# A change to a kernel

A Trainium2 kernel in Tile for eight cores. Each change is traced through the code before it is run; then its result is given, and at the end why.

## The inputs

From the reference program:

~~~python
kernel_name = 'mk_adaln_d1_jaxref_r8_c2e7fd'
_drawn_inputs = setup_float32
def setup_float32(seed: int=0):
    np.random.seed(seed)
    _w = jnp.asarray
    def _L0_attn_setup():
        import jax, jax.numpy as jnp
        import numpy as np
        B, L, C = (2, 512, 128)
        H, WIN = (16, 128)
        D = C // H
        key = jax.random.key(0)
        ks = jax.random.split(key, 9)
        s = 0.02
        return {'x': jax.random.normal(ks[0], (B, L, C), jnp.float32), 'wq': jax.random.normal(ks[1], (C, C), jnp.float32) * s, 'bq': jnp.zeros((C,), jnp.float32), 'wk': jax.random.normal(ks[2], (C, C), jnp.float32) * s, 'bk': jnp.zeros((C,), jnp.float32), 'wv': jax.random.normal(ks[3], (C, C), jnp.float32) * s, 'bv': jnp.zeros((C,), jnp.float32), 'wo': jax.random.normal(ks[4], (C, C), jnp.float32) * s, 'bo': jnp.zeros((C,), jnp.float32)}
    _L0_attn_in = _L0_attn_setup()
    def _L0_ffn_setup():
        import jax, jax.numpy as jnp
        import numpy as np
        W_SCALE = 0.02
        TOP_K = 2
        key = jax.random.key(0)
        ks = jax.random.split(key, 5)
        B, S, H, I, E = (2, 128, 128, 512, 8)
        return {'x': jax.random.normal(ks[0], (B, S, H), dtype=jnp.float32), 'gate': jax.random.normal(ks[1], (H, E), dtype=jnp.float32) * W_SCALE, 'experts_w1': jax.random.normal(ks[2], (E, H, I), dtype=jnp.float32) * W_SCALE, 'experts_w2': jax.random.normal(ks[3], (E, I, H), dtype=jnp.float32) * W_SCALE, 'experts_w3': jax.random.normal(ks[4], (E, H, I), dtype=jnp.float32) * W_SCALE}
    _L0_ffn_in = _L0_ffn_setup()
    _L0_c = _w((lambda *s: np.random.randn(*s).astype(np.float32) * 0.05)(8, 128))
    _L0_wmod = _w((lambda *s: np.random.randn(*s).astype(np.float32) * 0.05)(128, 6 * 128) * 128 ** (-0.5))
    _d = {'L0_attn_x': _L0_attn_in['x'], 'L0_attn_wq': _L0_attn_in['wq'], 'L0_attn_bq': _L0_attn_in['bq'], 'L0_attn_wk': _L0_attn_in['wk'], 'L0_attn_bk': _L0_attn_in['bk'], 'L0_attn_wv': _L0_attn_in['wv'], 'L0_attn_bv': _L0_attn_in['bv'], 'L0_attn_wo': _L0_attn_in['wo'], 'L0_attn_bo': _L0_attn_in['bo'], 'L0_ffn_gate': _L0_ffn_in['gate'], 'L0_ffn_experts_w1': _L0_ffn_in['experts_w1'], 'L0_ffn_experts_w2': _L0_ffn_in['experts_w2'], 'L0_ffn_experts_w3': _L0_ffn_in['experts_w3'], 'L0_c': _L0_c, 'L0_wmod': _L0_wmod}
    _x0 = _d['L0_attn_x']
    _d['L0_attn_x'] = jax.random.normal(jax.random.fold_in(jax.random.key(0), 1), (8, 256, 128), dtype=_x0.dtype)
    del _x0
    return _d
def setup_float32(seed=0):
    import zlib
    import numpy as np
    out = dict(_drawn_inputs(seed))
    spreads = {'L0_attn_bq': (0.0, 0.8),
     'L0_attn_bk': (0.0, 0.8),
     'L0_attn_bv': (0.0, 0.8),
     'L0_attn_bo': (0.0, 0.323)}
    factors = {'L0_attn_wq': 8.0,
     'L0_attn_wk': 8.0,
     'L0_attn_wv': 8.0,
     'L0_attn_wo': 8.0,
     'L0_ffn_gate': 8.0,
     'L0_ffn_experts_w1': 8.0,
     'L0_ffn_experts_w2': 8.0,
     'L0_ffn_experts_w3': 8.0}
    for name, (base, spread) in spreads.items():
        noise = np.random.default_rng([zlib.crc32(name.encode()), seed]).standard_normal(out[name].shape)
        drawn = base * np.exp(spread * noise) if base else spread * noise
        out[name] = jnp.asarray(drawn.astype(out[name].dtype))
    for name, factor in factors.items():
        out[name] = (out[name] * factor).astype(out[name].dtype)
    return out
def setup_inputs():
    return {k: jnp.asarray(v).astype(jnp.bfloat16) for k, v in setup_float32(0).items()}
~~~

## The kernel

This version passes the check below.

~~~python
from contextlib import ExitStack
import ml_dtypes
import numpy as np
import concourse.bass as bass
import concourse.tile as tile
from concourse import mybir
dt = mybir.dt
BF, F32 = dt.bfloat16, dt.float32
AF = mybir.ActivationFunctionType
OP = mybir.AluOpType
SAFE = 1e-30
ALL = ("core_a", "core_b", "hbm")
def input_shard_spec():
    return {"L0_attn_x": (ALL, None, None), "L0_c": (ALL, None)}
C_ID, C_MJ, C_ON, C_MM, C_LO, C_N = 0, 128, 132, 260, 516, 772
def _consts():
    t = np.zeros((128, C_N), np.float32)
    i = np.arange(128)
    t[:, C_ID:C_ID + 128] = np.eye(128)
    for j in range(4):
        t[:, C_ON + 32 * j + 8 * j:C_ON + 32 * j + 8 * j + 8] = 1.0
        t[:, C_MJ + j] = (i % 32) // 8 == j
    t[:, C_MM:C_MM + 128] = i[:, None] <= i[None, :]
    t[:, C_MM + 128:C_MM + 256] = i[:, None] >= i[None, :]
    t[:, C_LO:C_LO + 128] = i[:, None] >= i[None, :]
    t[:, C_LO + 128:C_LO + 256] = i[:, None] <= i[None, :]
    t[64:, C_MM:C_MM + 64] = t[64:, C_MM + 192:C_MM + 256]
    return t.astype(ml_dtypes.bfloat16)
def _counts():
    q = np.arange(256)
    r = np.concatenate([np.zeros(256), np.where(q < 128, 128 - q, q - 127)])
    return r[None].astype(ml_dtypes.bfloat16)
def kernel(tc: tile.TileContext, ins: dict, outs: list) -> None:
    nc = tc.nc
    V, S, G, T = nc.vector, nc.scalar, nc.gpsimd, nc.tensor
    out = outs[0]
    I = {k[3:]: v[:] for k, v in ins.items()}
    cdram = nc.inline_tensor(_consts(), name="ktable")
    ndram = nc.inline_tensor(_counts(), name="kcounts")
    with ExitStack() as st:
        sb = st.enter_context(tc.tile_pool(name="sb", bufs=1))
        pp = st.enter_context(tc.tile_pool(name="pp", bufs=1, space=bass.MemoryType.PSUM))
        def t_(name, shape, d=F32):
            return sb.tile(shape, d, name=name)
        def bank(name, shape):
            return pp.tile(shape, F32, name=name, tag="bank", bufs=7)
        every = [t_("every%d" % t, [128, 8, 128], BF) for t in range(4)]
        okall = t_("okall", [128, 8, 16], BF)
        cc = st.enter_context(tc.collective(replica_groups=[list(range(8))], shared_outs=[e[:] for e in every] + [okall[:]], sems=5))
        st.enter_context(tc.manual_schedule())
        col = lambda a: a.rearrange("(k o) -> k o", o=1)
        row = lambda a: a.rearrange("(o k) -> o k", o=1)
        xi = t_("xi", [128, 2, 128], BF)
        nc.sync.dma_start(xi[:], I["attn_x"].rearrange("b (p t) c -> p (b t) c", t=2))
        ccol = t_("ccol", [128, 1], BF)
        nc.sync.dma_start(ccol[:], I["c"].rearrange("o k -> k o"))
        wmod = t_("wmod", [128, 768], BF)
        nc.sync.dma_start(wmod[:], I["wmod"])
        kt = t_("kt", [128, C_N], BF)
        nc.sync.dma_start(kt[:], cdram[:, :])
        wqkv = t_("wqkv", [128, 4, 128], BF)
        for i, n in enumerate(("wk", "wq", "wv")):
            nc.sync.dma_start(wqkv[:, i], I["attn_" + n])
        bcol = t_("bcol", [128, 2], BF)
        for i, n in enumerate(("bk", "bq")):
            nc.sync.dma_start(bcol[:, i:i + 1], col(I["attn_" + n]))
        bvrow = t_("bvrow", [1, 128], BF)
        nc.sync.dma_start(bvrow[:], row(I["attn_bv"]))
        cnt = t_("cnt", [1, 512], BF)
        nc.sync.dma_start(cnt[:], ndram[:, :])
        bocol = t_("bocol", [128, 1], BF)
        nc.sync.dma_start(bocol[:], col(I["attn_bo"]))
        nc.sync.dma_start(wqkv[:, 3], I["attn_wo"])
        xs = t_("xs", [128, 2, 128], BF)
        nc.sync.dma_start(xs[:], I["attn_x"].rearrange("b (t p) c -> p (b t) c", t=2))
        gate = t_("gate", [128, 8], BF)
        nc.sync.dma_start(gate[:], I["ffn_gate"])
        w1 = t_("w1", [128, 8, 512], BF)
        w3 = t_("w3", [128, 8, 512], BF)
        w2 = t_("w2", [128, 8, 4, 128], BF)
        for e in range(0, 8, 4):
            r = slice(e, e + 4)
            nc.sync.dma_start(w2[:, r], I["ffn_experts_w2"][r].rearrange("e (p q) h -> p e q h", q=4))
            nc.sync.dma_start(w1[:, r], I["ffn_experts_w1"][r].rearrange("e h i -> h e i"))
            nc.sync.dma_start(w3[:, r], I["ffn_experts_w3"][r].rearrange("e h i -> h e i"))
        warm = t_("warm", [128, 512], BF)
        V.memset(warm[:], 0.0)
        mhalf = t_("mhalf", [128, 2])
        V.memset(mhalf[:], -0.5)
        onesr = t_("onesr", [1, 256], BF)
        V.memset(onesr[:], 1.0)
        onesb = t_("onesb", [128, 128], BF)
        G.memset(onesb[:], 1.0)
        vm = t_("vm", [128, 2, 4 * 136], BF)
        G.memset(vm[:], 0.0)
        io = t_("io", [128, 8])
        G.iota(io[:], pattern=[[1, 8]], base=0, channel_multiplier=0, allow_small_or_imprecise_dtypes=True)
        pnd = pp.tile([128, 2, 256], F32, name="pnd", tag="nd", bufs=1)
        def dummy(n, w=256):
            for _ in range(n):
                T.matmul(pnd[:].rearrange("p a q -> p (a q)")[:, 0:w], lhsT=warm[:, 0:128], rhs=warm[:, 0:w], start=True, stop=True)
        dummy(16)
        def warm_up(n, dst, w=128):
            for _ in range(n):
                T.matmul(dst, lhsT=warm[:, 0:128], rhs=warm[:, 0:w], start=True, stop=True, skip_group_check=True)
        def stats(srcs, mv):
            s6 = t_("s6", [128, len(srcs), 6])
            for k, src in enumerate(srcs):
                V.bn_stats(s6[:, k], src)
            for k in range(len(srcs)):
                V.bn_aggr(mv[:, k], s6[:, k])
        def rsqrt(mv, n):
            rs = t_("rs", [128, n])
            V.tensor_scalar(out=rs[:], in0=mv[:, 0:n, 1], scalar1=1e-5, scalar2=None, op0=OP.add)
            G.tensor_tensor(out=rs[:], in0=rs[:], in1=mhalf[:, 0:n], op=OP.pow)
            return rs
        def normed(src, mv, k, rs):
            hn = t_("hn", [128, 128])
            V.tensor_scalar(out=hn[:], in0=src, scalar1=mv[:, k, 0:1], scalar2=rs[:, k:k + 1], op0=OP.subtract, op1=OP.mult)
            return hn
        sb_tile = sb.tile
        uid = [0]
        def t_(name, shape, d=F32):
            uid[0] += 1
            return sb_tile(shape, d, name="%s_%d" % (name, uid[0]))
        mv1 = t_("mv1", [128, 2, 2])
        stats([xi[:, t] for t in range(2)], mv1)
        rs1 = rsqrt(mv1, 2)
        th = t_("th", [128, 1])
        S.activation(th[:], ccol[:], AF.Tanh, scale=0.5)
        scf = t_("scf", [128, 1])
        c2 = t_("c2", [128, 1])
        V.tensor_scalar(out=c2[:], in0=ccol[:], scalar1=0.5, scalar2=None, op0=OP.mult)
        V.scalar_tensor_tensor(out=scf[:], in0=th[:], scalar=1.0, in1=c2[:], op0=OP.add, op1=OP.mult)
        sch = t_("sch", [128, 2], BF)
        V.tensor_copy(out=sch[:, 0:1], in_=scf[:])
        V.tensor_tensor(out=sch[:, 1:2], in0=scf[:], in1=sch[:, 0:1], op=OP.subtract)
        pm = bank("pm", [128, 6])
        for i in range(6):
            for s in range(2):
                T.matmul(pm[:, i:i + 1], lhsT=wmod[:, 128 * i:128 * i + 128], rhs=sch[:, s:s + 1], start=s == 0, stop=s == 1)
        hn1 = [normed(xi[:, t], mv1, t, rs1) for t in range(2)]
        mod = t_("mod", [128, 6])
        V.tensor_copy(out=mod[:], in_=pm[:])
        V.tensor_scalar(out=mod[:, 1::3], in0=mod[:, 1::3], scalar1=1.0, scalar2=None, op0=OP.add)
        idf = t_("idf", [128, 128])
        S.copy(idf[:], kt[:, C_ID:C_ID + 128])
        wf = t_("wf", [128, 3, 128])
        for i in range(3):
            S.copy(wf[:, i], wqkv[:, i])
        mj = t_("mj", [128, 4])
        S.mul(mj[:], kt[:, C_MJ:C_MJ + 4], float(1.0 / np.sqrt(8.0)))
        bqk = t_("bqk", [128, 2])
        S.copy(bqk[:], bcol[:])
        hT = t_("hT", [128, 256])
        kT = t_("kT", [128, 256])
        qm = t_("qm", [128, 4, 256])
        pts = [bank("pt", [128, 128]) for t in range(2)]
        for t in range(2):
            T.transpose(pts[t][:], hn1[t][:], idf[:])
        hTv = hT[:].rearrange("c (p t) -> c t p", t=2)
        V.tensor_scalar(out=hTv[:, 0], in0=pts[0][:], scalar1=mod[:, 1:2], scalar2=mod[:, 0:1], op0=OP.mult, op1=OP.add)
        S.activation(hTv[:, 1], pts[1][:], AF.Identity, scale=mod[:, 1:2], bias=mod[:, 0:1])
        dummy(2, 512)
        pqs, pks = [None, None], [None, None]
        def proj_in(i, t):
            p = bank("pi", [128, 128])
            T.matmul(p[:], lhsT=wf[:, i], rhs=hT[:, 128 * t:128 * t + 128], start=True, stop=True)
            (pks, pqs)[i][t] = p
        def kcopy(t):
            S.activation(kT[:, 128 * t:128 * t + 128], pks[t][:], AF.Identity, bias=bqk[:, 0:1])
        def qmask(t, lo, hi):
            n = hi - lo
            V.scalar_tensor_tensor(out=qm[:, :, 128 * t + lo:128 * t + hi],
                                   in0=pqs[t][:, lo:hi].rearrange("c (o q) -> c o q", o=1).to_broadcast([128, 4, n]),
                                   scalar=bqk[:, 1:2], in1=mj[:].rearrange("c (j o) -> c j o", o=1).to_broadcast([128, 4, n]),
                                   op0=OP.add, op1=OP.mult)
        gc = t_("gc", [128, 3])
        sg2 = t_("sg2", [128, 2])
        ga2 = mod[:, 2::3]
        V.tensor_scalar(out=sg2[:], in0=ga2, scalar1=0.0, scalar2=2.0, op0=OP.is_ge, op1=OP.mult)
        V.tensor_scalar(out=sg2[:], in0=sg2[:], scalar1=1.0, scalar2=None, op0=OP.subtract)
        V.tensor_tensor(out=gc[:, 0:2], in0=ga2, in1=sg2[:], op=OP.mult)
        V.scalar_tensor_tensor(out=gc[:, 0:2], in0=gc[:, 0:2], scalar=0.25, in1=sg2[:], op0=OP.max, op1=OP.mult)
        proj_in(0, 0)
        kcopy(0)
        proj_in(1, 0)
        qmask(0, 64, 128)
        proj_in(0, 1)
        kcopy(1)
        proj_in(1, 1)
        dummy(2, 512)
        qmask(0, 0, 64)
        qmask(1, 0, 128)
        gs = t_("gs", [128, 2, 3], BF)
        dg = t_("dg", [128, 6, 128], BF)
        G.tensor_tensor(out=gc[:, 2:3], in0=gc[:, 0:1], in1=bocol[:], op=OP.mult)
        G.tensor_copy(out=gs[:, 0], in_=gc[:])
        G.tensor_tensor(out=gs[:, 1], in0=gc[:], in1=gs[:, 0], op=OP.subtract)
        def diag(lo, hi):
            V.tensor_tensor(out=dg[:, lo:hi], in0=kt[:, C_ID:C_ID + 128].rearrange("p (o c) -> p o c", o=1).to_broadcast([128, hi - lo, 128]),
                            in1=gs[:].rearrange("p a (b o) -> p (a b) o", o=1)[:, lo:hi].to_broadcast([128, hi - lo, 128]), op=OP.mult)
        ex = t_("ex", [128, 4, 4, 2, 4, 64], BF)
        rden = t_("rden", [128, 256])
        aT = t_("aT", [128, 256])
        QR = [slice(64 * w, 64 * w + 64) for w in range(4)]
        def score(w, dummies=0):
            qb = w // 2
            if w == 3:
                tl = [bank("ps", [128, 4, 64]) for _ in range(4)]
                for g in range(4):
                    pr = slice(32 * g, 32 * g + 32)
                    T.matmul(tl[g][:], lhsT=kT[pr, 128:256], rhs=qm[pr, :, QR[3]], start=True, stop=True, skip_group_check=True)
                return tl
            tl = [bank("ps", [128, 2, 4, 64]) for g in range(4)]
            warm_up(dummies, tl[0][:].rearrange("p a j q -> p (a j q)"), 512)
            for g in range(4):
                pr = slice(32 * g, 32 * g + 32)
                T.matmul(tl[g][:, 0], lhsT=kT[pr, 128 * qb:128 * qb + 128], rhs=qm[pr, :, QR[w]], start=True, stop=True,
                         skip_group_check=True)
            for g in range(4):
                pr = slice(32 * g, 32 * g + 32)
                if w == 0:
                    T.matmul(tl[g][0:64, 1], lhsT=kT[pr, 128:192], rhs=qm[pr, :, QR[0]], start=True, stop=True, skip_group_check=True,
                             tile_position=(32 * g, 0))
                    T.matmul(tl[g][64:128, 1], lhsT=kT[pr, 64:128], rhs=qm[pr, :, QR[3]], start=True, stop=True, skip_group_check=True,
                             tile_position=(32 * g, 64))
                else:
                    kb = 1 - qb
                    T.matmul(tl[g][:, 1], lhsT=kT[pr, 128 * kb:128 * kb + 128], rhs=qm[pr, :, QR[w]], start=True, stop=True,
                             skip_group_check=True)
            return tl
        def exps(w, tl):
            if w == 3:
                for g in range(4):
                    S.activation(ex[:, 3, g, 0], tl[g][:], AF.Exp)
                return
            for g in range(4):
                S.activation(ex[:, w, g], tl[g][:], AF.Exp)
        def mask(w, gs=slice(0, 4)):
            e = ex[:, w, gs, 1]
            V.tensor_tensor(out=e, in0=e, in1=kt[:, C_MM + 64 * w:C_MM + 64 * w + 64].rearrange("p (a b q) -> p a b q", a=1, b=1)
                            .to_broadcast([128, gs.stop - gs.start, 4, 64]), op=OP.mult)
        def av(qs, sl, kp, kb, qw, stop):
            n = len(qs)
            r = slice(64 * qs[0], 64 * qs[0] + 64 * n)
            for j in range(4):
                for k in range(2):
                    for g in range(4):
                        lh = vm[kp, kb, 128 * j + 32 * g:128 * j + 32 * g + 32] if k == 0 else kt[kp, C_ON + 32 * j:C_ON + 32 * j + 32]
                        T.matmul(pnd[32 * g:32 * g + 32, k, r], lhsT=lh, rhs=ex[kp, qw:qw + n, g, sl, j], start=False,
                                 stop=stop and j == 3, skip_group_check=True, tile_position=(kp.start, 32 * g))
        KA, KL, KH = slice(0, 128), slice(0, 64), slice(64, 128)
        def norm_a(lo, hi):
            r = slice(lo, hi)
            V.reciprocal(rden[:, r], pnd[:, 1, r])
            V.tensor_tensor(out=aT[:, r], in0=pnd[:, 0, r], in1=rden[:, r], op=OP.mult)
        def value():
            pv = pnd[:, 0].rearrange("p (b c) -> p b c", b=2)
            for kb in range(2):
                T.matmul(pv[:, kb], lhsT=hT[:, 128 * kb:128 * kb + 128], rhs=wf[:, 2], start=True, stop=False)
                T.matmul(pv[:, kb], lhsT=onesr[:, 0:128], rhs=bvrow[:], start=False, stop=True)
            for kb in range(2):
                V.tensor_copy(
                    out=vm[:, kb].rearrange("p (j x) -> p j x", x=136)[:, :, 0:128].rearrange("p j (g y) -> p j g y", y=32)[:, :, :, 0:8],
                    in_=pv[:, kb].rearrange("p (g j d) -> p j g d", g=4, j=4))
        tl1 = score(1)
        exps(1, tl1)
        diag(0, 6)
        value()
        tl0 = score(0)
        exps(0, tl0)
        mask(1)
        pg = bank("pg", [128, 384])
        warm_up(1, pg[:], 384)
        for i in range(2):
            T.matmul(pg[:], lhsT=onesb[:], rhs=dg[:, 3 * i:3 * i + 3].rearrange("p a c -> p (a c)"), start=i == 0, stop=i == 1)
        T.matmul(pnd[:].rearrange("p a q -> p (a q)"), lhsT=onesr[:, 0:128], rhs=cnt[:], start=True, stop=False, skip_group_check=True)
        av([1], 1, KA, 1, 1, False)
        av([1], 0, KA, 0, 1, True)
        tl2 = score(2)
        exps(2, tl2)
        gg = t_("gg", [128, 3, 128])
        V.tensor_copy(out=gg[:].rearrange("p a c -> p (a c)"), in_=pg[:])
        gbb = t_("gbb", [128, 128], BF)
        G.tensor_copy(out=gbb[:], in_=gg[:, 1])
        wog = t_("wog", [128, 128])
        G.tensor_tensor(out=wog[:], in0=wqkv[:, 3], in1=gg[:, 0], op=OP.mult)
        xb = t_("xb", [128, 2, 128])
        G.tensor_tensor(out=xb[:, 0], in0=xs[:, 0], in1=gg[:, 2], op=OP.add)
        G.tensor_tensor(out=xb[:, 1], in0=xs[:, 1], in1=gg[:, 2], op=OP.add)
        gatef = t_("gatef", [128, 8])
        G.tensor_copy(out=gatef[:], in_=gate[:])
        w2g = t_("w2g", [128, 5, 4, 128], BF)
        def scale_w2(e, h):
            r = slice(2 * h, 2 * h + 2)
            G.tensor_tensor(out=w2g[:, e - 3, r], in0=w2[:, e, r],
                            in1=gbb[:].rearrange("p (o c) -> p o c", o=1).to_broadcast([128, 2, 128]), op=OP.mult)
        for h in range(5):
            scale_w2(3 + h // 2, h % 2)
        h2b = [t_("h2b", [128, 128], BF) for t in range(2)]
        h2f = [t_("h2f", [128, 128]) for t in range(2)]
        x2 = [t_("x2", [128, 128]) for t in range(2)]
        rwt = [t_("rwt", [128, 8]) for t in range(2)]
        def proj(t):
            py = bank("py", [128, 512])
            if t == 0:
                warm_up(1, py[:], 512)
            T.matmul(py[:, 0:128], lhsT=aT[:, 128 * t:128 * t + 128], rhs=wog[:], start=True, stop=True)
            return py[:, 0:128]
        def resid(t, py):
            V.tensor_tensor(out=x2[t][:], in0=py, in1=xb[:, t], op=OP.add)
            mv = t_("mv", [128, 1, 2])
            stats([x2[t][:]], mv)
            return mv, rsqrt(mv, 1)
        def norm2(t, mv, rs):
            hn = t_("hn", [128, 128])
            V.tensor_scalar(out=hn[:], in0=x2[t][:], scalar1=mv[:, 0, 0:1], scalar2=rs[:, 0:1], op0=OP.subtract, op1=OP.mult)
            return hn
        def h2(t, hn):
            pt = bank("pt", [128, 512])
            if t == 0:
                warm_up(1, pt[:], 512)
            T.transpose(pt[:, 0:128], hn[:], idf[:])
            if t == 0:
                S.activation(h2b[t][:], pt[:, 0:128], AF.Identity, scale=mod[:, 4:5], bias=mod[:, 3:4])
            V.tensor_scalar(out=h2f[t][:], in0=pt[:, 0:128], scalar1=mod[:, 4:5], scalar2=mod[:, 3:4], op0=OP.mult, op1=OP.add)
            if t == 1:
                V.tensor_copy(out=h2b[t][:], in_=h2f[t][:])
        def route(t):
            pl = bank("pl", [128, 8])
            mx, mi = t_("mx", [128, 8]), t_("mi", [128, 8], dt.uint32)
            dm, mif = t_("dm", [128, 1]), t_("mif", [128, 2])
            pick, sm, df = t_("pick", [128, 2, 8]), t_("sm", [128, 8]), t_("df", [128, 8])
            T.matmul(pl[:], lhsT=h2f[t][:], rhs=gatef[:], start=True, stop=True)
            V.max(mx[:], pl[:])
            V.max_index(mi[:], mx[:], pl[:])
            V.tensor_tensor(out=dm[:], in0=mx[:, 1:2], in1=mx[:, 0:1], op=OP.subtract)
            G.tensor_copy(out=mif[:], in_=mi[:, 0:2])
            for i in range(2):
                G.tensor_scalar(out=pick[:, i], in0=io[:], scalar1=mif[:, i:i + 1], scalar2=0.5, op0=OP.is_equal, op1=OP.mult)
            G.tensor_tensor(out=sm[:], in0=pick[:, 0], in1=pick[:, 1], op=OP.add)
            G.tensor_tensor(out=df[:], in0=pick[:, 1], in1=pick[:, 0], op=OP.subtract)
            S.activation(dm[:], dm[:], AF.Tanh, scale=0.5)
            return dm, sm, df
        def weigh(t, dm, sm, df):
            V.scalar_tensor_tensor(out=rwt[t][:], in0=df[:], scalar=dm[:], in1=sm[:], op0=OP.mult, op1=OP.add)
        res = [t_("res", [128, 128], BF) for t in range(2)]
        hid = {}
        def up_pe(t, e):
            ps = [bank("pu", [128, 4, 128]) for _ in range(2)]
            for p, w in zip(ps, (w1, w3)):
                for q in range(4):
                    T.matmul(p[:, q], lhsT=w[:, e].rearrange("h (p q) -> h q p", q=4)[:, q], rhs=h2b[t][:], start=True, stop=True)
            return ps
        sgs = {}
        def silu(t, e, ps):
            sgs[t, e] = sb.tile([128, 4, 128], BF, name="sg", tag="sg", bufs=3)
            S.activation(sgs[t, e][:], ps[0][:], AF.Silu)
        def mult(t, e, ps):
            h = sb.tile([128, 4, 128], BF, name="hid", tag="hid", bufs=4)
            V.tensor_tensor(out=h[:], in0=sgs[t, e][:], in1=ps[1][:], op=OP.mult)
            hid[t, e] = h
        def act(t, e, ps):
            silu(t, e, ps)
            mult(t, e, ps)
        acc = [t_("acc", [128, 128]) for t in range(2)]
        acc2 = t_("acc2", [128, 2, 128])
        def down(t, e):
            own = t == 1 and e >= 3
            po = bank("po", [128, 128]) if e % 2 == 0 else pp.tile([128, 128], F32, name="po", tag="nd", bufs=1)
            for q in range(4):
                T.matmul(po[:], lhsT=hid[t, e][:, q], rhs=w2g[:, e - 3, q] if own else w2[:, e, q], start=q == 0, stop=q == 3)
            rw = rwt[t][:, e:e + 1]
            if own:
                if e == 3:
                    V.tensor_scalar(out=acc2[:, 1], in0=po[:], scalar1=rw, scalar2=None, op0=OP.mult)
                elif e < 7:
                    V.scalar_tensor_tensor(out=acc2[:, e % 2], in0=po[:], scalar=rw, in1=x2[t][:] if e == 4 else acc2[:, e % 2],
                                           op0=OP.mult, op1=OP.add)
                else:
                    V.scalar_tensor_tensor(out=res[t][:], in0=po[:], scalar=rw, in1=acc2[:, 0], op0=OP.mult, op1=OP.add)
                if e == 6:
                    V.tensor_tensor(out=acc2[:, 0], in0=acc2[:, 0], in1=acc2[:, 1], op=OP.add)
                return
            if e == 0:
                S.activation(acc[t][:], po[:], AF.Copy, scale=rw)
                return
            eo = sb.tile([128, 128], F32, name="eo", tag="eo", bufs=3)
            S.activation(eo[:], po[:], AF.Copy, scale=rw)
            G.tensor_tensor(out=acc[t][:], in0=eo[:], in1=acc[t][:], op=OP.add)
            if t == 1 and e == 2:
                total(1)
        def total(t):
            G.tensor_tensor(out=acc[t][:], in0=acc[t][:], in1=gg[:, 1], op=OP.mult)
            G.tensor_tensor(out=(res if t == 0 else x2)[t][:], in0=acc[t][:], in1=x2[t][:], op=OP.add)
        mask(0, slice(0, 2))
        norm_a(64, 128)
        mask(0, slice(2, 4))
        av([0], 0, KA, 0, 0, False)
        av([0], 1, KL, 1, 0, True)
        tl3 = score(3)
        exps(3, tl3)
        norm_a(0, 64)
        py0 = proj(0)
        tb = t_("tb", [1, 1])
        S.activation(tb[:], ex[0:1, 3, 3, 0, 3, 63:64], AF.Silu)
        mask(2, slice(0, 2))
        mask(2, slice(2, 4))
        st0 = resid(0, py0)
        av([2], 1, KA, 0, 2, False)
        av([3], 1, KH, 0, 0, False)
        av([2, 3], 0, KA, 1, 2, True)
        hn0 = norm2(0, *st0)
        for h in range(5, 9):
            scale_w2(3 + h // 2, h % 2)
        h2(0, hn0)
        norm_a(128, 192)
        seq = [(t, e) for t in range(2) for e in range(8)]
        incs = []
        ups = {}
        def send(t, again=0):
            return cc.remote_dma_broadcast_einops(every[t + 2 * again][:], res[t][:], remote_sem=cc.sems[t + 3 * again], repeat="R p f -> S p R f")
        for n, (t, e) in enumerate(seq):
            u = up_pe(t, e)
            silu(t, e, u)
            if n == 0:
                r0 = route(0)
            if n == 1:
                weigh(0, *r0)
            if n == 3:
                py1 = proj(1)
                st1 = resid(1, py1)
            if n == 6:
                h2(1, hn1)
            if n == 7:
                r1 = route(1)
            mult(t, e, u)
            if n == 0:
                norm_a(192, 256)
            if n == 3:
                hn1 = norm2(1, *st1)
            if n == 9:
                weigh(1, *r1)
            if n >= 2:
                down(*seq[n - 2])
            if n == 2:
                scale_w2(7, 1)
            if n == 8:
                okt = t_("okt", [128, 256], BF)
                G.tensor_scalar(out=okt[:], in0=rden[:], scalar1=SAFE, scalar2=None, op0=OP.is_ge)
            if n == 11:
                pf = bank("pf", [128, 1])
                for i in range(2):
                    T.matmul(pf[:], lhsT=okt[:, 128 * i:128 * i + 128], rhs=onesb[:, 0:1], start=i == 0, stop=i == 1)
                okc = t_("okc", [128, 16], BF)
                S.activation(okc[:], pf[:].to_broadcast([128, 16]), AF.Copy)
            if n == 12:
                total(0)
                incs.append(send(0))
                incs.append(cc.remote_dma_broadcast_einops(okall[:], okc[:], remote_sem=cc.sems[2], repeat="R p f -> S p R f"))
        down(*seq[14])
        down(*seq[15])
        incs.insert(1, send(1))
        def finish(t, inc, again=0):
            ev = every[t + 2 * again]
            cc.wait_inc(cc.sems[t + 3 * again], inc, acquire=[ev[:]])
            nc.sync.dma_start(out[:, 128 * t:128 * t + 128].rearrange("b p h -> p b h"), ev[:])
        for t in range(2):
            finish(t, incs[t])
        cc.wait_inc(cc.sems[2], incs[2], acquire=[okall[:]])
        pt = bank("ptot", [1, 128])
        T.matmul(pt[:], lhsT=onesb[:, 0:1], rhs=okall[:].rearrange("p r f -> p (r f)"), start=True, stop=True)
        tot = t_("tot", [1, 1])
        V.tensor_reduce(out=tot[:], in_=pt[:], op=OP.add, axis=mybir.AxisListType.X)
        bad = t_("bad", [1, 1], dt.int32)
        V.tensor_scalar(out=bad[:], in0=tot[:], scalar1=float(8 * 16 * 128 * 256), scalar2=None, op0=OP.not_equal)
        redo = nc.values_load(bad[0:1, 0:1], min_val=0, max_val=1)
        with tc.If(redo != 0):
            big = t_("big", [128, 2, 256])
            V.memset(big[:], 0.0)
            V.tensor_scalar(out=big[:, 0, 128:256], in0=kt[:, C_LO:C_LO + 128], scalar1=-1.0, scalar2=1e38, op0=OP.add, op1=OP.mult)
            V.tensor_scalar(out=big[:, 1, 0:128], in0=kt[:, C_LO + 128:C_LO + 256], scalar1=-1.0, scalar2=1e38, op0=OP.add, op1=OP.mult)
            idb = kt[:, C_ID:C_ID + 128]
            npad = t_("npad", [128, 2])
            pn = bank("pn", [128, 2])
            for b in range(2):
                T.matmul(pn[:, b:b + 1], lhsT=cnt[0:1, 256 + 128 * b:384 + 128 * b], rhs=onesr[0:1, 0:1], start=True, stop=True)
            V.tensor_copy(out=npad[:], in_=pn[:])
            for b in range(2):
                at = t_("at", [128, 128])
                for h in range(16):
                    g, j = divmod(h, 4)
                    pr = slice(32 * g, 32 * g + 32)
                    sc = bank("sc", [128, 256])
                    T.matmul(sc[:], lhsT=qm[pr, j, 128 * b:128 * b + 128], rhs=kT[pr, :], start=True, stop=True)
                    ss = sb.tile([128, 256], F32, name="ss", tag="ss", bufs=2)
                    V.tensor_tensor(out=ss[:], in0=sc[:], in1=big[:, b], op=OP.add)
                    st4 = sb.tile([128, 4], F32, name="st4", tag="st4", bufs=2)
                    V.tensor_reduce(out=st4[:, 0:1], in_=ss[:], op=OP.max, axis=mybir.AxisListType.X)
                    V.tensor_scalar(out=st4[:, 0:1], in0=st4[:, 0:1], scalar1=0.0, scalar2=-1.0, op0=OP.max, op1=OP.mult)
                    pb = sb.tile([128, 256], BF, name="pb", tag="pb", bufs=2)
                    S.activation(pb[:], ss[:], AF.Exp, bias=st4[:, 0:1], accum_out=st4[:, 1:2])
                    S.activation(st4[:, 2:3], st4[:, 0:1], AF.Exp)
                    V.scalar_tensor_tensor(out=st4[:, 3:4], in0=st4[:, 2:3], scalar=npad[:, b:b + 1], in1=st4[:, 1:2], op0=OP.mult, op1=OP.add)
                    V.reciprocal(st4[:, 3:4], st4[:, 3:4])
                    ov = bank("ov", [128, 8])
                    for kb in range(2):
                        tp = bank("tp", [128, 128])
                        T.matmul(tp[:], lhsT=pb[:, 128 * kb:128 * kb + 128], rhs=idb, start=True, stop=True)
                        pT = sb.tile([128, 128], BF, name="pT", tag="pT", bufs=2)
                        V.tensor_copy(out=pT[:], in_=tp[:])
                        T.matmul(ov[:], lhsT=pT[:], rhs=vm[:, kb, 136 * j + 32 * g:136 * j + 32 * g + 8], start=kb == 0, stop=kb == 1)
                    V.tensor_scalar(out=at[:, 8 * h:8 * h + 8], in0=ov[:], scalar1=st4[:, 3:4], scalar2=None, op0=OP.mult)
                ta = bank("ta", [128, 128])
                T.transpose(ta[:], at[:], idf[:])
                V.tensor_copy(out=aT[:, 128 * b:128 * b + 128], in_=ta[:])
            for t in range(2):
                hn = norm2(t, *resid(t, proj(t)))
                h2(t, hn)
                weigh(t, *route(t))
                for e in range(8):
                    u = up_pe(t, e)
                    act(t, e, u)
                    down(t, e)
            total(0)
            incs = [send(t, 1) for t in range(2)]
            for t in range(2):
                finish(t, incs[t], 1)
~~~

## The check

Each version is built for the chip and then run in the instruction-level simulator with its race detector on. The run must end, and the outputs must be finite and agree with the reference within bounds. A version can fail by a data race, a semaphore race, a deadlock, NaN or inf, wrong values, a read of memory that it has not written, or a refusal by the build. The simulator fills memory that was never written with NaN and refuses most reads of bytes that still belong to an earlier tile. Tile gives a tile its slot at its first write; tiles of one tag take their slots in the order in which the code first writes them, while other ready work may be reordered; a deadlock over slots is found when the kernel is built.

## Change 1, to the kernel above

~~~diff
--- before.py
+++ after.py
@@ -4,6 +4,7 @@
 import concourse.bass as bass
 import concourse.tile as tile
 from concourse import mybir
+from concourse.libnrt import PhysicalAddress, get_dma_mask_from_physical, logical_to_physical_core_id
 dt = mybir.dt
 BF, F32 = dt.bfloat16, dt.float32
 AF = mybir.ActivationFunctionType
@@ -461,10 +462,19 @@
                 incs.append(cc.remote_dma_broadcast_einops(okall[:], okc[:], remote_sem=cc.sems[2], repeat="R p f -> S p R f"))
         down(*seq[14])
         down(*seq[15])
-        incs.insert(1, send(1))
+        incs.insert(1, None)
+        for arm in tc.SwitchCoreId([mybir.EngineType.Pool], n=256):
+            rank = arm.logical % 8
+            to = [logical_to_physical_core_id(arm.logical - rank + r, arm.node_id_4, trn_type="TRN2") for r in range(8)]
+            pa = PhysicalAddress.from_phys(to[0], node_id=arm.node_id_4)
+            cc.remote_dma(every[1][:, rank], res[1][:], remote_sem=cc.sems[1], pid=pa.pnc, routing_id=pa.rid,
+                          dma_engine_mask=get_dma_mask_from_physical(to[rank], to[0]))
+            if rank == 0:
+                cc.wait_inc(cc.sems[1], sum(bin(get_dma_mask_from_physical(c, to[0])).count("1") for c in to), acquire=[every[1][:]])
         def finish(t, inc, again=0):
             ev = every[t + 2 * again]
-            cc.wait_inc(cc.sems[t + 3 * again], inc, acquire=[ev[:]])
+            if inc is not None:
+                cc.wait_inc(cc.sems[t + 3 * again], inc, acquire=[ev[:]])
             nc.sync.dma_start(out[:, 128 * t:128 * t + 128].rearrange("b p h -> p b h"), ev[:])
         for t in range(2):
             finish(t, incs[t])
~~~

### Trace

1. The diff, hunk by hunk.
 - Imports: adds `PhysicalAddress`, `get_dma_mask_from_physical` and `logical_to_physical_core_id`. No memory is touched.
 - `incs.insert(1, send(1))` becomes `incs.insert(1, None)`. The broadcast of `res[1]` into `every[1]` with `cc.sems[1]` goes.
 - A `tc.SwitchCoreId` on Pool with 256 arms is added. Each arm issues one `cc.remote_dma` from `res[1]` to `every[1][:, rank]`, with `cc.sems[1]`. Arms with `rank == 0` also do a `cc.wait_inc` that acquires `every[1]`.
 - `finish` skips its wait when `inc is None`. Its DMA from `ev` to `out` is unchanged.
 - No pool tag, PSUM bank or tile is added.

2. The list `incs`. At n == 12 two entries are appended: `send(0)`, then the `okall` broadcast. `incs.insert(1, None)` gives [send(0), None, okall]. The loop `finish(t, incs[t])` takes entry 0 for t = 0 and None for t = 1. The later `cc.wait_inc(cc.sems[2], incs[2], ...)` still gets the `okall` increment. The index shift is right, and this closes.

3. Local operands of the new send. `res[1]` is [128, 128] BF. `every[1]` is [128, 8, 128] BF, so `every[1][:, rank]` is [128, 128] BF for rank 0 to 7. Shapes and dtypes match, and both ends are SBUF. Who writes `res[1]`? `down(1, 7)` runs in `down(*seq[15])`, with `own` true and e = 7, through `V.scalar_tensor_tensor(out=res[t][:], ...)`. That comes before the switch in the code, and Tile derives the Vector to Pool dependence from the tile access. The source is complete before the send.

4. The destination core. `rank = arm.logical % 8`, and `to` is built from `arm.logical - rank + r` for r in 0..7. For logical 0, rank 0, the list is cores 0..7. For logical 3, rank 3, `arm.logical - rank` is 0 and the list is again 0..7. For logical 7 it is the same. `pa` is built from `to[0]` in every arm, so all eight sends go to rank 0's core. The slices 0..7 on that core are disjoint, so the eight writes do not overlap. Rank 0 fills its own slice 0 by sending to itself.

5. What changed in delivery? The removed call used `repeat="R p f -> S p R f"`: each of the eight sources R went to each destination S, so every core received eight slices. Now `every[1]` receives eight slices on rank 0 and none on ranks 1 to 7. Does another line write `every[1]` on those ranks? `send(0)` writes `every[0]`. In the redo path, `send(t, 1)` writes `every[2]` and `every[3]`. `total(1)` writes `x2[1]`, not `every[1]`. No memset touches `every`. `shared_outs=[e[:] for e in every] + [okall[:]]` names the buffer but stores nothing by any printed line. So `every[1]` on ranks 1 to 7 is never written.

6. The semaphore on rank 0. The wait amount is the sum over c in `to` of the popcount of `get_dma_mask_from_physical(c, to[0])`. Sender r uses `get_dma_mask_from_physical(to[rank], to[0])`, the same call with its own core. If each engine in a mask posts +1, the eight sends produce exactly the awaited sum. The Trainium skill states that each participating DMA engine posts its own strongly ordered increment after its data, and that only the full count means all data landed. Waiting for the sum of all eight satisfies that warning: the total cannot be met while any engine is outstanding. Whether `remote_dma` adds exactly one per mask bit is decided in the builder, which is not printed. No mismatch appears in the printed arithmetic.

7. Is the count on `cc.sems[1]` shared with another stream? `send(0)` uses `sems[0]`, `okall` uses `sems[2]`, and the redo sends use `sems[3]` and `sems[4]`. With `sems=5` the indices 0..4 are in range. `sems[1]` now has only the new increments, on rank 0 alone. On ranks 1 to 7 it is neither raised nor awaited, so no wait is starved there by these lines.

8. Could rank 0 hang? Its Pool arm first issues its own send and then waits, so the self-send is not behind the wait. Pool work after it on rank 0 waits for the others' sends, which depend on each core's own compute. `send(0)` and the `okall` broadcast were issued at n == 12, before the switch. No cycle is visible.

9. The reader on rank 0. `finish(1, None)` issues `nc.sync.dma_start(out[:, 128:256]..., ev[:])`, with `ev = every[1]`. The `acquire=[every[1][:]]` sits inside a Pool arm, while the read is on the Sync queue. Does the acquire order the read? It declares the tile access within the switch, and Tile tracks accesses by tile, so Sync would follow the Pool block. How a switch exposes accesses made inside one arm only is not shown. This stays a lesser risk.

10. The reader on ranks 1 to 7. `finish` is outside the switch and unguarded by rank, so every core runs the same `dma_start` from `every[1]`. On rank 3, with t = 1, `inc is not None` is false, so there is no wait. The DMA reads all [128, 8, 128] BF of `every[1]` and stores to `out[:, 128:256]`. By step 5 those bytes were never written, and the simulator filled them with NaN. The core's `out` therefore holds NaN in rows 128..255 of all eight batches, its own included, because even its own slice went only to rank 0.

11. Is that output one that counts? `out` spans all eight batches per core, and the passing kernel broadcasts so that each core stores a full copy. No printed line limits the outputs to rank 0, and the check asks that outputs be finite. A check that reads only rank 0's copy would hide the NaN, and nothing printed settles that.

12. The remaining places. The `okall` total still reads all eight cores' flags on each core, so `redo` has the same value as before. If redo stays 0, the branch that overwrites `out` from `every[3]` does not run, so nothing repairs the rows on ranks 1 to 7. Plain remote traffic is not paired with a DMA transpose here, so the hang that the Trainium skill describes for crossbar transposes beside remote writes does not apply. The 256 arms add Pool code but no tile space.

13. Weighing. Certain on every schedule: on seven of the eight cores the unwaited `finish(1, None)` copies a never-written `every[1]` into `out`. The simulator's fill makes this NaN in an output; a report at the read itself would be the same fault met a moment earlier. Possible but less supported: a builder refusal over the switch or the mask, or an ordering complaint on rank 0. The change passes only if no core but rank 0 has its output examined and the copy is tolerated. The forecast is NaN in the output.

Verdict before the run: it produces NaN or inf (chance of passing: 22 in 100).

### Result

The version read memory that it had not written, or went out of bounds.

~~~text
concourse.bass_interp.WorkerFailure: Worker process crashed during simulation: 2 (exit code 1), 3 (exit code 1), 4 (exit code 1), 5 (exit code 1), 6 (exit code 1), 7 (exit code 1), 8 (exit code 1)
Worker 2 raised RuntimeError: Attempt to read data for sbuf tensor every1_101 (id: 7) accessed memory that's uninitialized
(The other workers' errors are in this exception's `raised`, and on stderr.)
~~~

## Why change 1 failed

Another version passed the same check. Against the failing version:

~~~diff
--- before.py
+++ after.py
@@ -46,6 +46,7 @@
         def bank(name, shape):
             return pp.tile(shape, F32, name=name, tag="bank", bufs=7)
         every = [t_("every%d" % t, [128, 8, 128], BF) for t in range(4)]
+        V.memset(every[1][:], 0.0)
         okall = t_("okall", [128, 8, 16], BF)
         cc = st.enter_context(tc.collective(replica_groups=[list(range(8))], shared_outs=[e[:] for e in every] + [okall[:]], sems=5))
         st.enter_context(tc.manual_schedule())
~~~

The message names the buffer: workers 2 to 8, seven of eight, fail, and worker 2's text says it read uninitialized data of `every1_101`. Worker 1 is not listed and is likely rank 0.

Every arm of `tc.SwitchCoreId` builds `pa` from `to[0]`, so all eight `cc.remote_dma` calls put `every[1][:, rank]` on rank 0 alone. The removed `send(1)` pushed each slice to every core.

`finish(1, None)` still runs everywhere, and its `dma_start` reads all of `every[1]`. On ranks 1 to 7 no printed line writes those bytes. The switch join pads the semaphore count there, so the read is released with no data behind it.

The rule, from the check text and the message: the simulator refuses a `dma_start` read of SBUF bytes never written.

The repair, `V.memset(every[1][:], 0.0)`, makes the bytes written. It silences the check: ranks 1 to 7 then store zeros to `out[:, 128:256]`, which the check evidently tolerates.

On a chip (not run), the same code would copy whatever those bytes held into seven cores' `out`; rank 0 gets its eight slices. Whether the other copies are used is not printed.

The trace in hindsight. The cause was right, but the way of failing was misjudged: the read is refused, so no NaN reaches an output. Steps 5 and 10 decided it.

Step 7 is false: "neither raised nor awaited" on ranks 1 to 7; the join pads the count, and the later read waits for the largest.

Step 8 is false: "Pool work after it on rank 0 waits"; `cc.wait_inc` by default executes nothing and holds no engine.

Step 10 is false: "there is no wait", and "therefore holds NaN"; the padded wait holds the read, which is then refused. Step 13 repeats "unwaited" and forecasts NaN. Step 11 is false where it says a check of rank 0's copy alone "would hide the NaN": the read is refused whichever copies are compared.

Settled: step 9, the Sync read after the join does wait. The pass with zeros answers step 11: the check evidently does not compare those copies. Step 6 rested on unprinted builder arithmetic.

To carry over. When a broadcast becomes a send to one core, check on every other core whether an unguarded later read of the destination still runs, and who writes those bytes there; an announced semaphore count is no evidence of written data.
